# A change to a kernel

A Trainium2 kernel in raw Bass for eight cores. Each change is traced through the code before it is run; then its result is given, and at the end why.

## The inputs

From the reference program:

~~~python
kernel_name = 'mk_sandwich_d1_jaxref_4096_1839da'
def setup_inputs(seed: int = 0):
    np.random.seed(seed)
    _w = jnp.asarray
    def _L0_attn_setup():
        import math
        import jax, jax.numpy as jnp
        import numpy as np
        NUM_HEADS = 32
        HIDDEN = 4096
        HEAD_DIM = HIDDEN // NUM_HEADS
        NEG_INF = -1e+30
        def _alibi_slopes(n: int) -> jnp.ndarray:
            cp2 = 2 ** math.floor(math.log2(n))
            base = 2.0 ** (-2.0 ** (-(math.log2(cp2) - 3)))
            slopes = base ** np.arange(1, cp2 + 1, dtype=np.float64)
            if cp2 != n:
                extra_base = 2.0 ** (-2.0 ** (-(math.log2(2 * cp2) - 3)))
                rem = min(cp2, n - cp2)
                extra = extra_base ** np.arange(1, 1 + 2 * rem, 2, dtype=np.float64)
                slopes = np.concatenate([slopes, extra])
            return jnp.asarray(slopes, dtype=jnp.float32)
        key = jax.random.key(seed)
        k1, k2, k3 = jax.random.split(key, 3)
        B, S = (2, 2048)
        hidden_states = jax.random.normal(k1, (B, S, HIDDEN), dtype=jnp.float32)
        Wqkv = jax.random.normal(k2, (HIDDEN, NUM_HEADS * HEAD_DIM + 2 * HEAD_DIM), dtype=jnp.float32) * 0.02
        Wo = jax.random.normal(k3, (HIDDEN, HIDDEN), dtype=jnp.float32) * 0.02
        return {'hidden_states': hidden_states, 'Wqkv': Wqkv, 'Wo': Wo}
    _L0_attn_in = _L0_attn_setup()
    def _L0_ffn_setup():
        import jax, jax.numpy as jnp
        import numpy as np
        import math
        D = 4096
        TOKENS = (4, 2048)
        P = 0.8
        def conn_dense(kernel, x):
            w = jnp.where(kernel, jnp.asarray(1.0, x.dtype), jnp.asarray(-1.0, x.dtype))
            return x @ w
        def ei_dense(x, kernel, scale, p):
            in_dim = x.shape[-1]
            ne = round(in_dim * p)
            x_exc = x[..., :ne]
            x_inh = x[..., ne:]
            xx = jnp.concatenate([x_exc, -p / (1.0 - p) * x_inh], axis=-1)
            return scale * conn_dense(kernel, xx)
        key = jax.random.key(seed)
        ks = jax.random.split(key, 4)
        x = jax.random.normal(ks[0], (*TOKENS, D), dtype=jnp.float32)
        k0 = jax.random.bernoulli(ks[1], 0.5, (D, D))
        k1 = jax.random.bernoulli(ks[2], 0.5, (D, D))
        k2 = jax.random.bernoulli(ks[3], 0.5, (D, D))
        s = jnp.asarray(1.0 / math.sqrt(D), dtype=jnp.float32)
        return {'x': x, 'k0': k0, 's0': s, 'k1': k1, 's1': s, 'k2': k2, 's2': s}
    _L0_ffn_in = _L0_ffn_setup()
    _d = {
        "L0_attn_hidden_states": _L0_attn_in["hidden_states"],
        "L0_attn_Wqkv": _L0_attn_in["Wqkv"],
        "L0_attn_Wo": _L0_attn_in["Wo"],
        "L0_ffn_k0": _L0_ffn_in["k0"],
        "L0_ffn_s0": _L0_ffn_in["s0"],
        "L0_ffn_k1": _L0_ffn_in["k1"],
        "L0_ffn_s1": _L0_ffn_in["s1"],
        "L0_ffn_k2": _L0_ffn_in["k2"],
        "L0_ffn_s2": _L0_ffn_in["s2"],
    }
    _x0 = _d["L0_attn_hidden_states"]
    _d["L0_attn_hidden_states"] = jax.random.normal(jax.random.fold_in(jax.random.key(seed), 1), (8, 2048, 4096), dtype=_x0.dtype)
    del _x0
    return _d
~~~

## The kernel

This version passes the check below. Parts that the changes do not touch are left out, as marked.

~~~python
import math
import contextlib
import numpy as np
import ml_dtypes
import concourse.bass as bass
import concourse.mybir as mybir
from concourse.bass_utils import run_bass_kernel_spmd
F32 = mybir.dt.float32
BF16 = mybir.dt.bfloat16
U8 = mybir.dt.uint8
U32 = mybir.dt.uint32
F8 = mybir.dt.float8e4
AF = mybir.ActivationFunctionType
ALU = mybir.AluOpType
D = 4096
S = 2048
# ... lines 17 to 19 left out
TB = 512
# ... lines 21 to 30 left out
ROT = (0, 1, 7)
G3 = ((0, 1), (2, 3), (4, 5))
KIB = 512
# ... lines 34 to 48 stand in the diff
    return [float(np.float32(base ** (h + 1))) for h in range(NH)]
SLOPES = _slopes()
def _tier(h):
# ... lines 52 to 58 left out
def _subtiles(h, qq, kt):
    qs = max(0, kt * 128 - qq * 512)
# ... lines 61 to 83 left out
ORDER = [("qkv", 0), ("wo", 0),
         ("qkv", 1), ("f1", 0), ("f2", 0), ("f3", 0), ("wo", 1),
         ("qkv", 2), ("f1", 1), ("f2", 1), ("f3", 1), ("wo", 2),
# ... lines 87 to 108 stand in the diff
for _st in ORDER:
    if _st in LN_AT:
        LNI[LN_AT[_st]] = len(LNI)
XUSE = [(0, 0, tl) for tl in range(4)]
for _st in ORDER:
    if _st in LN2_AT:
        XUSE += [(2, LN2_AT[_st], tl) for tl in LN_ORDER[2]]
    if _st in LN_AT:
        _k, _i = LN_AT[_st]
        XUSE += [(_k, _i, tl) for tl in LN_ORDER[_k]]
XUSE += [(2, 3, tl) for tl in range(4)]
XI = {use: n for n, use in enumerate(XUSE)}
N1 = {use: n for n, use in enumerate([x for x in XUSE if x[0] == 1])}
N2 = {use: n for n, use in enumerate([x for x in XUSE if x[0] == 2])}
X_POOL = ([(1, 3, tl) for tl in LN_ORDER[1]]
          + [(2, 2, tl) for tl in range(4)] + [(2, 3, tl) for tl in range(4)])
# ... lines 125 to 131 stand in the diff
_use = {}
for _st in ORDER:
    for _m in range(NPIECES[_st]):
        _key = (1 if _st[0] in ("qkv", "wo") else 0, (BASE[_st] + _m) % NS)
        _use[_key] = _use.get(_key, 0) + 1
# ... lines 137 to 143 left out
for _st in ORDER:
# ... lines 145 to 148 left out
    if _st in LN2_AT:
        RQ["f", LN2_AT[_st]] = len(RQ)
    if _st in LN_AT:
        _k, _i = LN_AT[_st]
# ... lines 153 to 155 left out
def zrow(kind, i, tl):
    return 4 * LNI[kind, i] + LN_ORDER[kind].index(tl)
# ... lines 158 to 161 left out
def y_off(i, tl):
    if i == 0:
        return Y0[tl]
    return h_base(i) + (tl % 2) * HP + (2 + 2 * (tl // 2)) * SLOT
# ... lines 166 to 172 left out
ATT_TAIL = 7
def att_due(i):
    out = {}
# ... lines 176 to 182 stand in the diff
        m = j * 890 // (n + ATT_TAIL)
        out.setdefault((m // per, m % per), []).append(j)
    return out
ATT_BASE = {}
_j = 0
for _i in range(4):
    ATT_BASE[_i] = _j
# ... lines 190 to 196 stand in the diff
        return [6 + 6 * n for n in range(4)], [4 + 6 * n for n in range(4)]
    if stage[0] == "qkv":
        return [7 + 7 * n for n in range(4)], [5 + 7 * n for n in range(4)]
    return [6 + 6 * n for n in range(4)], [4 + 6 * n for n in range(4)]
def build_program():
    nc = bass.Bass("TRN2", target_bir_lowering=False)
    x_h = nc.dram_tensor("x", [S, D], F32, kind="ExternalInput").ap()
    wq_h = nc.dram_tensor("wq", [34, 128, D], F32, kind="ExternalInput").ap()
    wo_h = nc.dram_tensor("wo", [32, 128, D], F32, kind="ExternalInput").ap()
# ... lines 206 to 214 left out
    x1_h = nc.dram_tensor("x1sp", [S, D], F32, kind="Internal").ap()
# ... lines 216 to 221 left out
    def sbt(name, shape, dt):
        return ctx.enter_context(nc.sbuf_tensor(name, shape, dt))
    big = sbt("big", [128, 144 * KIB], BF16)
# ... lines 225 to 227 left out
    xf = sbt("xf", [128, D], F32)
# ... lines 229 to 244 left out
    rsy = sbt("rsy", [128, 4], F32)
# ... lines 246 to 252 left out
    pb = [ctx.enter_context(nc.psum_tensor(f"pb{n}", [128, 512], F32))
# ... lines 254 to 256 left out
    def sem(name):
        return ctx.enter_context(nc.semaphore(name))
# ... lines 259 to 262 left out
    sPc = sem("sPc")
    sEvA = sem("sEvA")
# ... lines 265 to 278 left out
    sRs = sem("sRs")
    sZN = sem("sZN")
    sTr = sem("sTr")
# ... lines 282 to 287 stand in the diff
    sOUT = [[sem("sOUTS0"), sem("sOUTS1")], [sem("sOUTP0"), sem("sOUTP1")]]
    sWB = [sem(f"sWB{n}") for n in range(NS)]
    sRaw = [sem(f"sRaw{n}") for n in range(4)]
# ... lines 291 to 307 left out
    def piece(n):
        return ring[:, (n % NS) * 1024:(n % NS) * 1024 + 1024]
    def piece8(n):
# ... lines 311 to 323 stand in the diff
            :, :, slot * SLOT + c * 128:slot * SLOT + (c + 1) * 128]
    def op_tile(base, slot, hp, c):
        lo = base + hp * HP + slot * SLOT + c * 128
        return big[:, lo:lo + 128]
    def op_half(base, slot, hp):
        lo = base + hp * HP + slot * SLOT
        return big[:, lo:lo + SLOT]
    def ytm(i, tl, lo, hi):
        return big[:, y_off(i, tl) + lo:y_off(i, tl) + hi]
# ... lines 333 to 343 stand in the diff
            slot = (0, 3)[tl // 2] if r < 2 else (1, 2)[tl // 2]
            lo = h_base(i) + (tl % 2) * HP + slot * SLOT + (r % 2) * 1024
# ... lines 346 to 352 stand in the diff
    def raw(u):
        return big[:, RAW[u % 4]:RAW[u % 4] + 4 * KIB].bitcast(U32)
    def code(u):
        return big[:, CODE[u % 4]:CODE[u % 4] + 4 * KIB].bitcast(U32)
# ... lines 357 to 377 left out
        def wait_ge(self, s, v):
            if v > self.seen.get(id(s), 0):
                self.seen[id(s)] = v
                self.e.wait_ge(s, v)
    def w8_unit(u, lo, hi):
# ... lines 383 to 387 left out
                uu // 8, :, (uu % 8) // 2]
        at = (uu % 2) * 1024
# ... lines 390 to 398 stand in the diff
                    ).then_inc(sRaw[u % 4], 16)
    def code_store(e, u):
# ... lines 401 to 418 left out
    def x_load(e, use):
        kind, i, tl = use
        u = XI[use]
        r0 = i * TB + tl * 128
        src = x1_h if kind == 2 else x_h
        for hf in range(2):
# ... lines 425 to 441 stand in the diff
        for hf in range(2):
            if kind == 1:
                e.wait_ge(sX1, 2 * N1[use] + hf + 1)
                e.dma_start(out=x1_h[r0:r0 + 128, hf * 2048:(hf + 1) * 2048],
                            in_=xf[:, hf * 2048:(hf + 1) * 2048]
                            ).then_inc(sX1S[x_queue(use)][hf], 16)
            if kind == 2:
                e.wait_ge(sO2, 2 * N2[use] + hf + 1)
                e.dma_start(out=out_h[r0:r0 + 128, hf * 2048:(hf + 1) * 2048],
                            in_=row(use)[:, hf * 2048:(hf + 1) * 2048]
                            ).then_inc(sOUT[x_queue(use)][hf], 16)
    with ctx:
        with nc.Block() as blk:
            @blk.sync
            def _(sy):
                for dst, src in ((idt[:], id_h), (onr[:], onr_h),
                                 (tri[:], tri_h), (cs[:], cs_h), (eb[:], eb_h),
                                 (sv1[:], sv_h)):
                    sy.dma_start(out=dst, in_=src).then_inc(sCon, 16)
            @blk.tensor
            def _(t):
# ... lines 463 to 466 left out
            def _(v):
# ... lines 468 to 476 left out
        with nc.Block() as blk:
            @blk.gpsimd
            def _(gp):
                gw = Once(gp)
                def ring_load(stage):
                    kind, i = stage
                    for m in range(NPIECES[stage]):
                        n = BASE[stage] + m
                        p, q = m // 4, m % 4
                        if kind == "qkv":
                            src = (wqb_h if i else wq_h)[QKV_ORDER[p]]
                        else:
                            src = (wob_h if i else wo_h)[p]
                            if i:
                                gw.wait_ge(sCpO[p // 8], 16 * 8)
                        if stage == ("qkv", 1) and m % 16 == 15:
                            copy(m // 16)
                        if n >= NS:
                            gw.wait_ge(sPc, n - NS + 1)
                            if n - NS < BACK:
                                gp.wait_ge(sWB[n % NS], 16 * back_count(n - NS))
                        gp.dma_start(out=piece(n), in_=src[:, q * 1024:(q + 1) * 1024]
                                     ).then_inc(sW[1][n % NS], 16)
                def copy(c):
                    gp.dma_start(out=wob_h[c], in_=wo_h[c]).then_inc(sCpO[c // 8], 16)
                ring_load(("qkv", 0))
                ring_load(("wo", 0))
                written_back(gp, BACK)
                ring_load(("qkv", 1))
                for u in range(N_UNITS):
                    raw_load(gp, u)
                    if u >= 4 and u % 3 == 1 and u < 76:
                        copy(8 + (u - 4) // 3)
                ring_load(("wo", 1))
                ring_load(("qkv", 2))
                ring_load(("wo", 2))
                ring_load(("qkv", 3))
                ring_load(("wo", 3))
                for use in X_POOL[:8]:
                    x_load(gp, use)
                    x_store(gp, use)
                for use in X_POOL[8:]:
                    if use == (2, 3, 3):
                        gw.wait_ge(sPc, BASE["f3", 3])
# ... lines 521 to 523 left out
                for hf in range(2):
                    gp.wait_ge(sOUT[0][hf], 16 * 8)
                    gp.wait_ge(sOUT[1][hf], 16 * 8)
            @blk.sync
            def _(sy):
                sw = Once(sy)
                def ring_load(stage):
                    kind, i = stage
                    layer = FFN.index(kind)
                    for m in range(112):
                        n = BASE[stage] + m
                        sw.wait_ge(sPc, n - NS + 1)
# ... lines 536 to 541 left out
                def write_back(stage, p):
                    dst = wqb_h[QKV_ORDER[p]]
                    for q in range(4):
                        n = BASE[stage] + 4 * p + q
                        sy.wait_ge(sW[1][n % NS], 16 * LAND[n][1])
                        sy.dma_start(out=dst[:, q * 1024:(q + 1) * 1024],
                                     in_=piece(n)).then_inc(sWB[n % NS], 16)
                for tl in range(4):
                    for hf in range(2):
                        sy.dma_start(
                            out=row((0, 0, tl))[:, hf * 2048:(hf + 1) * 2048],
# ... lines 553 to 569 stand in the diff
                    made_store(sy, u)
                    if u + 2 < N_UNITS:
                        code_store(sy, u + 2)
                    if u == N_UNITS - 12:
                        x_load(sy, (2, 0, 0))
# ... lines 575 to 590 left out
            def _(t):
                tw = Once(t)
                free = {}
                def bank(b):
                    if b in free:
                        tw.wait_ge(*free[b])
                    return pb[b]
                def landed(n):
                    tw.wait_ge(sW[LAND[n][0]][n % NS], 16 * LAND[n][1])
                def pv(i, j):
                    h, kt = att_steps(i)[j]
                    qs, wd, _ = _subtiles(h, i, kt)
                    g = ATT_BASE[i] + j
                    hh = i * NH + h
                    tw.wait_ge(sEXP, g + 1)
# ... lines 606 to 621 left out
                def back(i, h):
                    hh = i * NH + h
                    tw.wait_ge(sATe, 2 * hh + 2)
# ... lines 625 to 629 left out
                def att(i, j):
                    steps = att_steps(i)
                    n = len(steps)
                    if 2 <= j < n + 2:
                        pv(i, j - 2)
                    if 5 <= j < n + 5 and steps[j - 5][1] == 4 * i + 3:
                        back(i, steps[j - 5][0])
                    if j >= n:
                        return
# ... lines 639 to 649 stand in the diff
                    L = zrow(kind, i, tl)
                    tw.wait_ge(sZN, L + 1)
                    src = zn(kind, i, tl)
                    for r in quarters:
# ... lines 654 to 659 left out
                        m.then_inc(sTr, 1)
                        free[b] = (sTev, 4 * L + r + 1)
                def beside(stage, p, r):
                    if stage in LN_AT:
                        kind, i = LN_AT[stage]
# ... lines 665 to 674 stand in the diff
                                landed(BASE[stage] + 4 * p + q)
                            for tl in range(4):
                                for c in range(32):
# ... lines 678 to 708 stand in the diff
                        for g in range(4):
                            p = 4 * s + g
                            if s == 0:
                                tw.wait_ge(sATv, i * NH + 8 * (g + 1))
                            for tl in range(4):
# ... lines 714 to 716 left out
                                for ii in range(8):
                                    c = g * 8 + ii
                                    n = BASE[stage] + 4 * p + ii // 2
                                    if ii % 2 == 0:
# ... lines 721 to 727 stand in the diff
                                        m.then_inc(sPc, 1)
                                if g == 3:
                                    free[b] = (sEvA, EVAB[stage] + 4 * s + tl + 1)
                                beside(stage, p, tl)
                def ready(stage, k, c, q0):
                    if q0 is None:
                        return
                    if k == 0 and c == 0:
                        tw.wait_ge(sOp, 3 * (q0 + 12) + 3)
                    if k == 0 and c > 12:
                        tw.wait_ge(sOp, 3 * (q0 + c) + 1)
                    if k == 1 and c == 14:
                        tw.wait_ge(sOp, 3 * (q0 + 14) + 3)
                    if k == 1 and c == 15:
                        tw.wait_ge(sOp, 3 * (q0 + 15) + 2)
                    if k == 2 and c == 15:
                        tw.wait_ge(sOp, 3 * (q0 + 15) + 3)
                def hidden(stage, src, q0, due, ai, off):
                    for p in range(16):
                        q = QB[stage] + p
                        a, b, g = (ROT[(q + x) % 3] for x in range(3))
                        for k in range(7):
# ... lines 750 to 753 left out
                            elif k == 3:
                                tw.wait_ge(sM2, q + 1)
                            else:
                                tw.wait_ge(sVd, 6 * q + (1, 2, 3)[k - 4])
                            landed(n)
                            for c in range(16):
# ... lines 760 to 767 left out
                                if c == 15:
                                    m.then_inc(sPc, 1)
# ... lines 770 to 870 left out
                due, ai = {}, None
                for stage in ORDER:
                    kind, i = stage
                    if kind == "qkv":
                        tw.wait_ge(sTev, 16 * (LNI[0, i] + 1))
# ... lines 876 to 879 left out
                    elif stage == ("f1", 0):
                        tw.wait_ge(sTev, 4 * (zrow(1, 0, 3) + 1))
# ... lines 882 to 886 left out
                    elif kind == "f1":
                        tw.wait_ge(sSum, 2 * i)
                        ai = ATT_AT.get(stage)
                        due = att_due(ai) if ai else {}
# ... lines 891 to 898 left out
            def _(v):
                vw = Once(v)
                def codes(u):
                    vw.wait_ge(sRaw[u % 4], 16 * (u // 4 + 1))
                    if u == 0:
                        vw.wait_ge(sTr, 4 * (zrow(1, 0, 3) + 1))
                    if u >= 4:
                        vw.wait_ge(sUsed, u - 3)
                        vw.wait_ge(sCSt[u % 4], 16 * (u // 4))
# ... lines 908 to 910 left out
                def unit_sums(u):
                    r = raw(u)
# ... lines 913 to 919 stand in the diff
                                    r4[:, 0:1, :].broadcast_to([128, 3, 256]),
                                    ALU.bitwise_xor)
# ... lines 922 to 950 left out
                def plain_out(tile):
                    layer, p = tile // 32, tile % 32 // 2
                    vw.wait_ge(sUsed, 2 * (tile // 2) + 2)
# ... lines 954 to 962 left out
                def plain_stats(j, b):
                    vw.wait_ge(sY0, 8 * j + b + 1)
# ... lines 965 to 975 left out
                def normalise(use):
                    kind, i, tl = use
                    L = zrow(*use)
                    vw.wait_ge(sRs, RQ["x", kind, i, tl] + 1)
                    if L > 1:
                        vw.wait_ge(sTr, 4 * (L - 1))
                    v.tensor_scalar(zn(kind, i, tl), row(use), mvx[:, L % 2, 0:1],
# ... lines 983 to 990 stand in the diff
                def ln0(i):
                    for tl in LN_ORDER[0]:
                        use = (0, i, tl)
                        landed_row(use)
                        row_stats(use)
                        yield
                        normalise(use)
                        yield
# ... lines 999 to 1006 left out
                def ln1(i):
                    vw.wait_ge(sRs, RQ["y", i] + 1)
                    v.scalar_tensor_tensor(c1[:, i, :], mvy[:, :, 0], -1.0,
                                           rsy[:, :], ALU.mult, ALU.mult)
                    for n, tl in enumerate(LN_ORDER[1]):
                        use = (1, i, tl)
# ... lines 1013 to 1021 stand in the diff
                        row_stats(use)
                        yield
                        normalise(use)
                        yield
                        if n == 2 and i > 0:
                            vw.wait_ge(sTev, 4 * (zrow(1, i, 2) + 1))
                            sums(i, 0)
                            yield
                    if i > 0:
                        vw.wait_ge(sTev, 4 * (zrow(1, i, 3) + 1))
                        sums(i, 1)
                        yield
                def ln2(i):
                    vw.wait_ge(sRs, RQ["f", i] + 1)
# ... lines 1036 to 1044 left out
                    for tl in range(4):
                        use = (2, i, tl)
                        for hf in range(2):
                            if i == 3:
                                vw.wait_ge(sEnd[tl], 32)
                            else:
                                vw.wait_ge(sXL[x_queue(use)][hf], 16 * x_count(use))
                            lo, hi = hf * 2048, (hf + 1) * 2048
                            part = row(use)[:, lo:hi]
# ... lines 1054 to 1065 left out
                def att_side(i, j):
                    steps = att_steps(i)
                    n = len(steps)
                    if j < n:
                        h, kt = steps[j]
                        g = ATT_BASE[i] + j
                        if kt >= 4 * i:
                            vw.wait_ge(sST, g + 1)
# ... lines 1074 to 1076 left out
                    if 2 <= j < n + 2 and steps[j - 2][1] in (4 * i + 1, 4 * i + 3):
# ... lines 1078 to 1080 left out
                        vw.wait_ge(sPV, ATT_BASE[i] + j - 1)
                        if hh >= 2:
                            vw.wait_ge(sAT, hh - 1)
                        v.reciprocal(rec[:, 2 * z:2 * z + 2], pb[PV0 + z][:, 128::256])
                        v.drain()
                        for x in range(2):
                            m = v.tensor_scalar(
                                AN[:, hh % 2, 2 * z + x, :],
                                pb[PV0 + z][:, 256 * x:256 * x + 128],
                                rec[:, 2 * z + x:2 * z + x + 1], None, ALU.mult)
                        m.then_inc(sATe, 1)
                    if 6 <= j < n + 6 and steps[j - 6][1] == 4 * i + 3:
# ... lines 1093 to 1099 stand in the diff
                    layer = FFN.index(stage[0])
                    a, b, g = (ROT[(q + x) % 3] for x in range(3))
                    s2, s8 = svec[:, 4 + layer:5 + layer], svec[:, 7 + layer:8 + layer]
# ... lines 1103 to 1107 left out
                    vw.wait_ge(sPc, BASE[stage] + 7 * p + k + 1)
                    if k == 1:
                        vw.wait_ge(sM2, q + 1)
                        v.tensor_tensor(e, half(b), e, ALU.add).then_inc(sVd, 1)
                    if k == 2:
                        vw.wait_ge(sVd, 6 * q + 1)
# ... lines 1114 to 1118 left out
                    if k == 4:
                        vw.wait_ge(sVd, 6 * q + 3)
# ... lines 1121 to 1147 left out
                def last(i, j, k):
# ... lines 1149 to 1152 left out
                    lo, hi = j * 512, j * 512 + 512
                    if k == 0:
                        return
                    vw.wait_ge(sPc, BASE[stage] + 28 * j + 4 * k + 4)
                    for r in range(2):
                        ps = pb[bks[r]][:, :]
                        e, e2, f = (t512(n, r) for n in range(3))
                        if k == 1:
                            vw.wait_ge(sM23, 2 * jj + r + 1)
                            v.tensor_tensor(e, ps, e, ALU.add).then_inc(sV3, 1)
                        if k == 2:
                            vw.wait_ge(sV3, 12 * jj + r + 1)
                            v.tensor_tensor(e2, ps, e, ALU.subtract).then_inc(sV3, 1)
# ... lines 1166 to 1169 left out
                        if k == 4:
                            vw.wait_ge(sV3, 12 * jj + 2 + r + 1)
                            v.tensor_tensor(e2, ps, e2, ALU.add)
                            v.tensor_copy(y3tm(i, 2 + r, lo, hi), ps).then_inc(sV3, 1)
                        if k == 5:
                            vw.wait_ge(sV3, 12 * jj + 4 + r + 1)
                            v.tensor_tensor(y3tm(i, r, lo, hi), ps, f, ALU.add
                                            ).then_inc(sV3, 1)
                        if k == 6:
                            vw.wait_ge(sV3, 12 * jj + 6 + r + 1)
                            v.tensor_tensor(y3tm(i, 2 + r, 2048 + lo, 2048 + hi),
                                            ps, e2, ALU.add).then_inc(sV3, 1)
# ... lines 1182 to 1188 left out
                def slice_stats(stage, s):
                    for tl in range(4):
                        vw.wait_ge(sEvA, EVAB[stage] + 4 * s + tl + 1)
# ... lines 1192 to 1199 left out
                for _ in ln0(0):
                    pass
                due, ai = {}, None
                work = unit_work()
# ... lines 1204 to 1209 stand in the diff
                        for _ in ln1(0):
                            pass
                        codes(0)
                        codes(1)
                    elif kind in ("f1", "f2") and i == 0:
                        due = att_due(1)
                        for t in range(32):
                            tile = t if kind == "f1" else 32 + t
# ... lines 1218 to 1238 left out
                    elif kind in ("f1", "f2"):
                        if kind == "f1":
                            ai = ATT_AT.get(stage)
                            due = att_due(ai) if ai else {}
# ... lines 1243 to 1284 left out
            def _(s):
                sw = Once(s)
# ... lines 1287 to 1301 left out
                def t_evac(kind, i, tl):
                    L = zrow(kind, i, tl)
                    for r in range(4):
                        sw.wait_ge(sTr, 4 * L + r + 1)
                        s.activation(
                            t_dst(kind, i, tl, r).rearrange("p (c n) -> p c n", n=128),
                            pt[T0 + r % 2][:, :, :], AF.Identity).then_inc(sTev, 1)
# ... lines 1309 to 1314 left out
                def beside(stage, p):
                    if stage in LN_AT:
                        kind, i = LN_AT[stage]
                        for n, tl in enumerate(LN_ORDER[kind]):
                            if t_slots(stage)[1][n] == p:
                                rstd_row(kind, i, tl)
                def exps(i, j):
                    h, kt = att_steps(i)[j]
                    qs, wd, subs = _subtiles(h, i, kt)
                    g = ATT_BASE[i] + j
                    sw.wait_ge(sST, g + 1)
                    if kt >= 4 * i:
                        sw.wait_ge(sMSK, diag_count(i) + 4 * h + kt - 4 * i + 1)
                    if g >= 4:
                        sw.wait_ge(sPV, g - 3)
                    for off, w, delta in subs:
                        col = EB_COLS[h, delta]
                        m = s.activation(PT[:, g % 4, off:off + w],
                                         pb[S0 + g % 2][:, off:off + w],
                                         AF.Exp, bias=eb[:, col:col + 1], scale=SCALE)
                    m.then_inc(sEXP, 1)
                def plain_out(tile):
                    layer, p = tile // 32, tile % 32 // 2
                    sw.wait_ge(sHalf, tile // 2 + 1)
# ... lines 1339 to 1344 left out
                due, ai = {}, None
                for stage in ORDER:
# ... lines 1347 to 1357 stand in the diff
                                m = s.activation(KT[:, i * TB:(i + 1) * TB],
                                                 ps[:, :], AF.Identity)
                            elif p == 1:
                                m = s.activation(
                                    Vb[:, 4 * i:4 * i + 4, 0:128],
# ... lines 1363 to 1369 stand in the diff
                            beside(stage, p)
                        if i == 0:
                            for j in range(120, 128):
                                exps(0, j)
                    elif kind in ("f1", "f2") and i == 0:
                        due = att_due(1)
                        for t in range(32):
                            tile = t if kind == "f1" else 32 + t
# ... lines 1378 to 1383 left out
                    elif kind == "f3" and i == 0:
                        for j in range(4):
                            for b in range(8):
                                if b < 7:
                                    sw.wait_ge(sL0, 7 * j + b + 1)
                                else:
                                    sw.wait_ge(sUsed, 64 + 8 * j + 8)
                                o, tl = b // 4, b % 4
                                lo = (4 * o + j) * 512
                                s.activation(y3tm(0, tl, lo, lo + 512), pb[b][:, :],
                                             AF.Identity).then_inc(sY0, 1)
                        all_stored(s)
                    elif kind in ("f1", "f2"):
                        if kind == "f1":
                            ai = ATT_AT.get(stage)
                            due = att_due(ai) if ai else {}
# ... lines 1400 to 1402 left out
                        for m in range(112):
# ... lines 1404 to 1407 left out
                            if m % 7 == 0:
                                q = QB[stage] + m // 7
                                sw.wait_ge(sPc, BASE[stage] + m + 1)
# ... lines 1411 to 1442 left out
                for tl in range(4):
                    for hf in range(2):
                        part = row((2, 3, tl))[:, hf * 2048:(hf + 1) * 2048]
# ... lines 1446 to 1474 left out
def kernel(L0_attn_hidden_states, L0_attn_Wqkv, L0_attn_Wo,
# ... lines 1476 to 1478 left out
    wo = _by_slices(np.asarray(L0_attn_Wo, dtype=np.float32))
# ... lines 1480 to 1494 left out
~~~

## The check

Each version is built for the chip and then run in the instruction-level simulator with its race detector on. The run must end, and the outputs must be finite and agree with the reference within bounds. A version can fail by a data race, a semaphore race, a deadlock, NaN or inf, wrong values, a read of memory that it has not written, or a refusal by the build. The simulator fills memory that was never written with NaN and refuses most reads of bytes that still belong to an earlier tile.

## Change 1, to the kernel above

~~~diff
--- before.py
+++ after.py
@@ -34,15 +34,20 @@
 GA, GB, QO = 0, 56 * KIB, 112 * KIB
 XN = 56 * KIB
 G0 = 80 * KIB
-Y0 = (40 * KIB, 48 * KIB, 88 * KIB, 96 * KIB)
-RAW = (32 * KIB, 36 * KIB, 71 * KIB, 75 * KIB)
-CODE = tuple((40 + 4 * n) * KIB for n in range(4))
-MADE = tuple((56 + 5 * n) * KIB for n in range(3))
+Y0 = (48 * KIB, 56 * KIB, 64 * KIB, 72 * KIB)
+RAW = (48 * KIB, 52 * KIB, 64 * KIB, 68 * KIB)
+CODE = (56 * KIB, 60 * KIB, 72 * KIB, 76 * KIB)
+MADE = (32 * KIB, 37 * KIB, 42 * KIB)
+XN_AT = (48 * KIB, 80 * KIB, XN, XN)
+Q_AT = (0, QO, QO, QO)
+ALONE = 10
 HP = 28 * KIB
 SLOT = 4 * KIB
 SLOT_OF = (0, 2, 4, 1, 3, 6, 5)
 ZNO = (GA, GA + 28 * KIB)
-ROW_AT = (None, QO, QO + 16 * KIB, GA + 8 * KIB)
+ROW_AT = (None, QO, QO + 16 * KIB, GA + 16 * KIB)
+ROW_B = 32 * KIB
+ZN01 = (32 * KIB, 40 * KIB)
 END_AT = (None, QO, QO + 16 * KIB, GA + 32 * KIB)
 def _slopes():
     base = 2.0 ** (-2.0 ** (-(math.log2(32) - 3)))
@@ -87,22 +92,23 @@
          ("qkv", 3), ("f1", 2), ("f2", 2), ("wo", 3), ("f3", 2),
          ("f1", 3), ("f2", 3), ("f3", 3)]
 FFN = ("f1", "f2", "f3")
-LN_AT = {("wo", 0): (0, 1), ("qkv", 1): (1, 0), ("wo", 1): (0, 2),
+LN_AT = {("qkv", 0): (0, 1), ("qkv", 1): (1, 0), ("wo", 1): (0, 2),
          ("qkv", 2): (1, 1), ("wo", 2): (0, 3), ("qkv", 3): (1, 2),
          ("f3", 2): (1, 3)}
 LN2_AT = {("wo", 1): 0, ("wo", 2): 1, ("f1", 3): 2}
 ATT_AT = {("f1", 0): 1, ("f1", 1): 2, ("f1", 2): 3}
 QKV_ORDER = [32, 33] + list(range(32))
-NTILES = {"qkv": 34, "wo": 32}
-NPIECES = {(_k, _i): {"qkv": 136, "wo": 128}.get(_k, 112 if _i else 0)
-           for _k, _i in ORDER}
+TILES = {("qkv", 0): 34, ("qkv", 1): ALONE, ("qkv", 2): 34, ("qkv", 3): 34}
+NPIECES = {(_k, _i): {"qkv": 4 * TILES.get((_k, _i), 0), "wo": 128}.get(
+    _k, 112 if _i else 0) for _k, _i in ORDER}
 LN_ORDER = {0: (0, 1, 2, 3), 1: (0, 2, 1, 3), 2: (0, 1, 2, 3)}
 BASE, EVAB, QB, JB = {}, {}, {}, {}
 _n = _ea = _q = _j3 = 0
 for _st in ORDER:
     BASE[_st], EVAB[_st], QB[_st], JB[_st] = _n, _ea, _q, _j3
     _n += NPIECES[_st]
-    _ea += NTILES.get(_st[0], 0)
+    _ea += {"wo": 32, "qkv": TILES.get(_st, 0)}.get(_st[0], 0)
+    _ea += 34 - ALONE if _st == ("qkv", 0) else 0
     _q += 16 if _st[0] in ("f1", "f2") and _st[1] else 0
     _j3 += 4 if _st[0] == "f3" and _st[1] else 0
 LNI = {(0, 0): 0}
@@ -125,7 +131,7 @@
 def x_queue(use):
     return 1 if use in X_POOL else 0
 def x_count(use, kind=None):
-    same = [x for x in XUSE[4:] if x_queue(x) == x_queue(use)
+    same = [x for x in XUSE[12:] if x_queue(x) == x_queue(use)
             and kind in (None, x[0])]
     return same.index(use) + 1
 LAND = {}
@@ -176,7 +182,9 @@
     n = len(att_steps(i))
     if i == 0:
         for j in range(n - 8):
-            out.setdefault((4 + j // 4, 2 * (j % 4) + 1), []).append(j)
+            p = 4 + j // 4
+            e = 2 * (j % 4) + 1 if p < ALONE else 4 * (j % 4) + 3
+            out.setdefault((p, e), []).append(j)
         return out
     per = 14 if i == 1 else 4
     for j in range(n + ATT_TAIL):
@@ -190,7 +198,17 @@
     _j += len(att_steps(_i))
 def diag_count(i):
     return sum(NH * 4 for _ in range(i))
+def q_done(i, p):
+    if i == 0 and p >= ALONE:
+        return EVAB["qkv", 0] + 2 * p - ALONE + 1
+    if i == 1 and p >= ALONE:
+        return EVAB["qkv", 0] + 2 * p - ALONE + 2
+    return EVAB["qkv", i] + p + 1
 def t_slots(stage):
+    if stage == ("qkv", 0):
+        return [3, 4, 5, 6], [2, 3, 4, 5]
+    if stage == ("qkv", 1):
+        return [3, 5, 7, 9], [1, 3, 5, 7]
     if stage[0] == "wo":
         if stage in LN2_AT:
             return [15 + 5 * n for n in range(4)], [13 + 5 * n for n in range(4)]
@@ -282,6 +300,9 @@
     sTev = sem("sTev")
     sXL = [[sem("sXLS0"), sem("sXLS1")], [sem("sXLP0"), sem("sXLP1")]]
     sRow = [sem(f"sRow{n}") for n in range(4)]
+    sRowL = [sem("sRowL0"), sem("sRowL1")]
+    sRowS = [sem("sRowS0"), sem("sRowS1")]
+    sQ0 = sem("sQ0")
     sX1 = sem("sX1")
     sX1S = [[sem("sX1SS0"), sem("sX1SS1")], [sem("sX1SP0"), sem("sX1SP1")]]
     sO2 = sem("sO2")
@@ -311,13 +332,13 @@
         return ring8[:, (n % NS) * 2048:(n % NS) * 2048 + 2048]
     def pieceu(n):
         return ringu[:, (n % NS) * 2048:(n % NS) * 2048 + 2048]
-    def qf(h):
-        return big[:, QO + h * TB:QO + (h + 1) * TB]
-    def xn_moving(c):
-        return big[:, XN:XN + 4 * D].rearrange("p (t f) -> p t f", t=4)[
+    def qf(i, h):
+        return big[:, Q_AT[i] + h * TB:Q_AT[i] + (h + 1) * TB]
+    def xn_moving(i, c):
+        return big[:, XN_AT[i]:XN_AT[i] + 4 * D].rearrange("p (t f) -> p t f", t=4)[
             :, :, c * 128:(c + 1) * 128]
-    def xn_tile(tl, c):
-        lo = XN + tl * D + c * 128
+    def xn_tile(i, tl, c):
+        lo = XN_AT[i] + tl * D + c * 128
         return big[:, lo:lo + 128]
     def op_moving(base, slot, c):
         return big[:, base:base + 2 * HP].rearrange("p (h x) -> p h x", h=2)[
@@ -333,11 +354,11 @@
     def y3tm(i, tl, lo, hi):
         return big[:, y3_off(i, tl) + lo:y3_off(i, tl) + hi]
     def zn(kind, i, tl):
-        lo = ZNO[tl % 2] if kind == 0 else y_off(i, tl)
+        lo = (ZN01 if i < 2 else ZNO)[tl % 2] if kind == 0 else y_off(i, tl)
         return big[:, lo:lo + D]
     def t_dst(kind, i, tl, r):
         if kind == 0:
-            lo = XN + tl * D + r * 1024
+            lo = XN_AT[i] + tl * D + r * 1024
         elif i == 0:
             lo = tl * D + r * 1024
         else:
@@ -346,7 +367,9 @@
         return big[:, lo:lo + 1024]
     def row(use):
         kind, i, tl = use
-        if (kind, i) in ((0, 0), (2, 3)) and tl:
+        if (kind, i) == (1, 0) and LN_ORDER[1].index(tl) % 2:
+            return big[:, ROW_B:ROW_B + 2 * D].bitcast(F32)
+        if (kind, i) in ((0, 0), (0, 1), (2, 3)) and tl:
             lo = (ROW_AT if kind == 0 else END_AT)[tl]
             return big[:, lo:lo + 2 * D].bitcast(F32)
         return xf[:, :]
@@ -390,9 +413,9 @@
         return rows[lo:hi, :, at:at + 1024].rearrange("k p f -> p k f")
     def raw_load(e, u):
         if u == 0:
-            e.wait_ge(sTr, 4 * (zrow(0, 1, 3) + 1))
+            e.wait_ge(sTr, 4 * (zrow(1, 0, LN_ORDER[1][0]) + 1))
         if u == 2:
-            e.wait_ge(sPc, BASE["f1", 0])
+            e.wait_ge(sTr, 4 * (zrow(1, 0, LN_ORDER[1][1]) + 1))
         if u >= 4:
             e.wait_ge(sMade, u - 3)
         e.dma_start(out=raw(u).bitcast(U8), in_=k_h[u // 32][u % 32]
@@ -425,17 +448,39 @@
             before = XUSE[u - 1]
             if before[0] < 2:
                 e.wait_ge(sZN, zrow(*before) + 1)
-            if before[0] == 1:
+            if before == (1, 0, LN_ORDER[1][3]):
+                e.wait_ge(sRowS[0], 64)
+                e.wait_ge(sRowS[1], 64)
+            elif before[0] == 1:
                 e.wait_ge(sX1S[x_queue(before)][hf], 16 * x_count(before, 1))
             if before[0] == 2 and before[1] < 3:
                 e.wait_ge(sOUT[x_queue(before)][hf], 16 * x_count(before, 2))
-            if kind == 2:
+            if kind == 2 and i > 0:
                 spill = (1, i, tl)
                 e.wait_ge(sX1S[x_queue(spill)][hf], 16 * x_count(spill, 1))
             e.dma_start(out=row(use)[:, hf * 2048:(hf + 1) * 2048],
                         in_=src[r0:r0 + 128, hf * 2048:(hf + 1) * 2048]
                         ).then_inc(sEnd[tl] if (kind, i) == (2, 3)
                                    else sXL[x_queue(use)][hf], 16)
+    def x1_load(e, n):
+        tl = LN_ORDER[1][n]
+        if n == 0:
+            e.wait_ge(sZN, zrow(0, 1, 0) + 1)
+        if n == 1:
+            e.wait_ge(sTr, 4 * (zrow(0, 1, 3) + 1))
+        if n > 1:
+            e.wait_ge(sRowS[n % 2], 32)
+        for hf in range(2):
+            e.dma_start(out=row((1, 0, tl))[:, hf * 2048:(hf + 1) * 2048],
+                        in_=x_h[tl * 128:tl * 128 + 128, hf * 2048:(hf + 1) * 2048]
+                        ).then_inc(sRowL[n % 2], 16)
+    def x1_store(e, n):
+        tl = LN_ORDER[1][n]
+        for hf in range(2):
+            e.wait_ge(sX1, 2 * N1[1, 0, tl] + hf + 1)
+            e.dma_start(out=x1_h[tl * 128:tl * 128 + 128, hf * 2048:(hf + 1) * 2048],
+                        in_=row((1, 0, tl))[:, hf * 2048:(hf + 1) * 2048]
+                        ).then_inc(sRowS[n % 2], 16)
     def x_store(e, use):
         kind, i, tl = use
         r0 = i * TB + tl * 128
@@ -553,17 +598,23 @@
                             in_=x_h[tl * 128:tl * 128 + 128,
                                     hf * 2048:(hf + 1) * 2048]
                             ).then_inc(sRow[tl], 16)
+                for tl in range(4):
+                    sy.wait_ge(sZN, zrow(0, 0, tl) + 1)
+                    for hf in range(2):
+                        sy.dma_start(
+                            out=row((0, 1, tl))[:, hf * 2048:(hf + 1) * 2048],
+                            in_=x_h[TB + tl * 128:TB + tl * 128 + 128,
+                                    hf * 2048:(hf + 1) * 2048]
+                            ).then_inc(sRow[tl], 16)
                 for p in range(34):
                     write_back(("qkv", 0), p)
-                    if p == 5:
-                        x_load(sy, (0, 1, 0))
-                for tl in range(1, 4):
-                    x_load(sy, (0, 1, tl))
-                x_load(sy, (1, 0, LN_ORDER[1][0]))
-                for n, tl in enumerate(LN_ORDER[1]):
-                    x_store(sy, (1, 0, tl))
-                    if n < 3:
-                        x_load(sy, (1, 0, LN_ORDER[1][n + 1]))
+                    if p == 20:
+                        x1_load(sy, 0)
+                        x1_load(sy, 1)
+                for n in range(4):
+                    x1_store(sy, n)
+                    if n < 2:
+                        x1_load(sy, n + 2)
                 code_store(sy, 0)
                 code_store(sy, 1)
                 for u in range(N_UNITS):
@@ -639,11 +690,11 @@
                     h, kt = steps[j]
                     qs, wd, _ = _subtiles(h, i, kt)
                     g = ATT_BASE[i] + j
-                    tw.wait_ge(sEvA, EVAB["qkv", i] + 2 + h + 1)
+                    tw.wait_ge(sEvA, q_done(i, h + 2))
                     bank(S0 + g % 2)
                     t.matmul(pb[S0 + g % 2][:, 0:wd],
                              KT[:, kt * 128:(kt + 1) * 128],
-                             qf(h)[:, qs:TB],
+                             qf(i, h)[:, qs:TB],
                              start=True, stop=True).then_inc(sST, 1)
                     free[S0 + g % 2] = (sEXP, g + 1)
                 def transposes(kind, i, tl, quarters=range(4)):
@@ -665,10 +716,30 @@
                         for n, slot in enumerate(t_slots(stage)[0]):
                             if slot == p:
                                 transposes(kind, i, LN_ORDER[kind][n], (r,))
+                def q_tile(stage, p, i, b, due, e0):
+                    out = pb[b][:, :].rearrange("p (t n) -> p t n", t=4)
+                    for c in range(32):
+                        n = BASE[stage] + 4 * p + c // 8
+                        if c % 8 == 0:
+                            landed(n)
+                        m = t.matmul(out,
+                                     piece(n)[:, (c % 8) * 128:(c % 8 + 1) * 128],
+                                     xn_moving(i, c),
+                                     start=(c == 0), stop=(c == 31))
+                        if stage == ("qkv", 0) and p >= ALONE and i == 0:
+                            if c == 31:
+                                m.then_inc(sQ0, 1)
+                        elif c % 8 == 7:
+                            m.then_inc(sPc, 1)
+                        if c % 4 == 3:
+                            for j in due.get((p, e0 + c // 4), []):
+                                att(0, j)
+                        if c % 8 == 7:
+                            beside(stage, p, c // 8)
                 def qkv(i, due):
                     stage = ("qkv", i)
-                    for p in range(34):
-                        b = p % 2
+                    for p in range(TILES[stage]):
+                        b = 0 if i == 0 and p >= ALONE else p % 2
                         bank(b)
                         if p == 1:
                             for q in range(4):
@@ -678,31 +749,20 @@
                                     n = BASE[stage] + 4 * p + c // 8
                                     m = t.matmul(
                                         pb[b][:, tl * 128:(tl + 1) * 128],
-                                        xn_tile(tl, c),
+                                        xn_tile(i, tl, c),
                                         piece(n)[:, (c % 8) * 128:(c % 8 + 1) * 128],
                                         start=(c == 0), stop=(c == 31))
                                     if tl == 3 and c % 8 == 7:
                                         m.then_inc(sPc, 1)
                         else:
-                            out = pb[b][:, :].rearrange("p (t n) -> p t n", t=4)
-                            for c in range(32):
-                                n = BASE[stage] + 4 * p + c // 8
-                                if c % 8 == 0:
-                                    landed(n)
-                                m = t.matmul(out,
-                                             piece(n)[:, (c % 8) * 128:(c % 8 + 1) * 128],
-                                             xn_moving(c),
-                                             start=(c == 0), stop=(c == 31))
-                                if c % 8 == 7:
-                                    m.then_inc(sPc, 1)
-                                if c % 4 == 3 and c < 31:
-                                    for j in due.get((p, c // 4), []):
-                                        att(0, j)
-                                if c % 8 == 7:
-                                    beside(stage, p, c // 8)
-                        for j in due.get((p, 7), []):
-                            att(0, j)
-                        free[b] = (sEvA, EVAB[stage] + p + 1)
+                            q_tile(stage, p, i, b, due, 0)
+                        free[b] = (sEvA, q_done(i, p))
+                        if i == 0 and p >= ALONE:
+                            if p == ALONE:
+                                tw.wait_ge(sTev, 4 * (zrow(0, 1, 3) + 1))
+                            bank(1)
+                            q_tile(stage, p, 1, 1, due, 8)
+                            free[1] = (sEvA, q_done(1, p))
                 def wo(i):
                     stage = ("wo", i)
                     for s in range(8):
@@ -721,7 +781,7 @@
                                         landed(n)
                                     m = t.matmul(
                                         pb[b][:, :],
-                                        qf(c)[:, tl * 128:tl * 128 + 128],
+                                        qf(i, c)[:, tl * 128:tl * 128 + 128],
                                         piece(n)[:, (ii % 2) * 512:(ii % 2 + 1) * 512],
                                         start=(c == 0), stop=(c == 31))
                                     if tl == 3 and ii % 2 == 1:
@@ -913,7 +973,7 @@
                     r4 = r.rearrange("p (n f) -> p n f", n=4)
                     o5 = made(u).rearrange("p (n f) -> p n f", n=5)
                     if u == 0:
-                        vw.wait_ge(sPc, BASE["f1", 0])
+                        vw.wait_ge(sRowS[1], 64)
                     if u >= 3:
                         vw.wait_ge(sMSt[u % 3], 16 * (u // 3))
                     v.tensor_tensor(o5[:, 0:5:2, :], r4[:, 1:4, :],
@@ -983,8 +1043,11 @@
                                     rsx[:, L % 2:L % 2 + 1],
                                     ALU.subtract, ALU.mult).then_inc(sZN, 1)
                 def landed_row(use):
-                    if XI[use] < 4:
-                        vw.wait_ge(sRow[use[2]], 32)
+                    if use[0] == 0 and use[1] < 2:
+                        vw.wait_ge(sRow[use[2]], 32 * use[1] + 32)
+                    elif use[:2] == (1, 0):
+                        n = LN_ORDER[1].index(use[2])
+                        vw.wait_ge(sRowL[n % 2], 32 * (n // 2) + 32)
                     else:
                         for hf in range(2):
                             vw.wait_ge(sXL[x_queue(use)][hf], 16 * x_count(use))
@@ -1013,9 +1076,10 @@
                         landed_row(use)
                         for hf in range(2):
                             lo, hi = hf * 2048, (hf + 1) * 2048
+                            part = row(use)[:, lo:hi]
                             v.scalar_tensor_tensor(
-                                xf[:, lo:hi], ytm(i, tl, lo, hi),
-                                rsy[:, tl:tl + 1], xf[:, lo:hi],
+                                part, ytm(i, tl, lo, hi),
+                                rsy[:, tl:tl + 1], part,
                                 ALU.mult, ALU.add).then_inc(sX1, 1)
                         v.drain()
                         yield
@@ -1093,7 +1157,7 @@
                         h = steps[j - 6][0]
                         vw.wait_ge(sAT, i * NH + h + 1)
                         v.tensor_copy(
-                            qf(h).rearrange("p (t n) -> p t n", t=4),
+                            qf(i, h).rearrange("p (t n) -> p t n", t=4),
                             pt[AT0][:, 0:4, :]).then_inc(sATv, 1)
                 def hidden(stage, dst, p, k):
                     q = QB[stage] + p
@@ -1204,6 +1268,8 @@
                 for stage in ORDER:
                     kind, i = stage
                     if kind == "qkv" and i == 0:
+                        for _ in ln0(1):
+                            pass
                         for j in range(128 + ATT_TAIL):
                             att_side(0, j)
                     elif kind == "qkv" and i == 1:
@@ -1347,11 +1413,22 @@
                     kind, i = stage
                     if kind == "qkv":
                         due = att_due(0) if i == 0 else {}
-                        for p in range(34):
+                        for p in range(TILES[stage]):
                             for e in range(8):
                                 for j in due.get((p, e), []):
                                     exps(0, j)
                             turned(stage, p)
+                            if i == 0 and p >= ALONE:
+                                sw.wait_ge(sQ0, p - ALONE + 1)
+                                s.activation(qf(0, p - 2), pb[0][:, :], AF.Identity
+                                             ).then_inc(sEvA, 1)
+                                for e in range(8, 16):
+                                    for j in due.get((p, e), []):
+                                        exps(0, j)
+                                sw.wait_ge(sPc, BASE[stage] + 4 * p + 4)
+                                s.activation(qf(1, p - 2), pb[1][:, :], AF.Identity
+                                             ).then_inc(sEvA, 1)
+                                continue
                             sw.wait_ge(sPc, BASE[stage] + 4 * p + 4)
                             ps = pb[p % 2]
                             if p == 0:
@@ -1363,7 +1440,7 @@
                                     ps[:, :].rearrange("p (a b) -> p a b", b=128),
                                     AF.Identity)
                             else:
-                                m = s.activation(qf(p - 2), ps[:, :], AF.Identity)
+                                m = s.activation(qf(i, p - 2), ps[:, :], AF.Identity)
                             m.then_inc(sEvA, 1)
                             if p == 0 and i > 0:
                                 rstd(("y", i - 1), mvy[:, :, 1], rsy[:, :])
~~~

### Trace

1. The hunks in order.
 - Layout: `Y0`, `RAW`, `CODE`, `MADE` and `ROW_AT[3]` move. `XN_AT`, `Q_AT`, `ALONE = 10`, `ROW_B` and `ZN01` are new.
 - Schedule: `LN_AT` runs (0,1) inside ("qkv",0) instead of ("wo",0). `TILES` cuts ("qkv",1) to 10 tiles, and `EVAB` grows by 24 after ("qkv",0).
 - `x_count` skips 12 uses. `att_due(0)` uses e up to 15 for p >= 10. `q_done` is new, and `t_slots` gets its own lists for ("qkv",0) and ("qkv",1).
 - New semaphores `sRowL`, `sRowS`, `sQ0`. `qf`, `xn_moving`, `xn_tile`, `zn`, `t_dst` and `row` take the new addresses.
 - `raw_load`, `x_load`, `x1_load`, `x1_store` and the sync queue change their loads, stores and waits.
 - PE: `q_tile` and a second Q tile in bank 1 for block 1. DVE: `landed_row`, `ln1` on `part`, `ln0(1)` before `att_side`. ACT: two evacuations per p >= 10.

2. Addresses, in KIB units. Q of block 0 is 0..32, zn buffers 32..40 and 40..48, XN of block 0 48..80, XN of block 1 80..112, Q of block 1 112..144. Rows (0,·,1) and (0,·,2) are 112..128 and 128..144, and row 3 is 16..32.
 Does an early Q write hit a live row? `qf(0, p - 2)` for p = 2..9 covers 0..8, clear of 16..32. `qf(0,16)` comes at p = 18, and `qf(1,8)`, at 120, comes at p = 10 after bank 1's matmul. At p = 10 the PE passes `tw.wait_ge(sTev, 4 * (zrow(0, 1, 3) + 1))`, which follows the transposes and so the normalises of all four rows. That closes the overlap.

3. Counters for evacuation. p = 10, block 0: `EVAB + 20 - 10 + 1` = EVAB + 11; block 1: EVAB + 12; p = 33: EVAB + 57 and EVAB + 58. The total is 34 + 24 = 58, as `_ea` adds. For ("qkv",0) each piece gets one `sPc`, since the i = 0 pass of p >= 10 increments `sQ0` instead and the i = 1 pass `sPc`. Both counts agree.

4. Row loads for (0,1). Sync waits `sZN` of (0,0,tl) and then adds 32 to `sRow[tl]`; `landed_row` waits 32·1 + 32 = 64. The earlier load of 32 has already been consumed by the normalise whose `sZN` gates the new one. This holds for tl = 0 through 3.

5. Is there a cycle where `ln0(1)` meets attention inside ("qkv",0)? DVE now runs `for _ in ln0(1): pass` to its end before the first `att_side(0, 0)`. For each tl that generator calls `normalise`, which has `vw.wait_ge(sRs, RQ["x", kind, i, tl] + 1)`. The value comes from ACT's `rstd_row`, called in `beside(stage, p)` at the slots `[2, 3, 4, 5]`.
 First trips: tl = 0, L = 4, rstd at p = 2; `sTr >= 12` is met by block 0's transposes (the wo-independent start of qkv waits `sTev` 16). The row's transposes follow at p = 3. tl = 1, L = 5: rstd at p = 3, `sTr >= 16`, met. tl = 2, L = 6: rstd only at p = 4, `sTr >= 20`, met by the p = 3 transposes. tl = 3: rstd at p = 5, `sTr >= 24`, met by p = 4's.

6. ACT's order at one p is: first the loop `for e in range(8): for j in due.get((p, e), []): exps(0, j)`, then `turned`, then the evacuation, and `beside(stage, p)` last. `att_due(0)` puts j = 0 at p = 4 + 0 = 4, e = 2·0 + 1 = 1. So at p = 4 `exps(0, 0)` comes before `rstd_row` for n = 2.
 `exps(0, 0)`: i = 0, so `kt >= 4 * i` is true for every kt, and it executes `sw.wait_ge(sMSK, diag_count(i) + 4 * h + kt - 4 * i + 1)`. `diag_count(0)` is 0, so the target is at least 1.

7. Who raises `sMSK`? The printed consumer side is `att_side` on DVE: `if kt >= 4 * i: vw.wait_ge(sST, g + 1)`, followed by left-out lines 1074 to 1076, where the mask work belongs. The increment itself is left out. The scores sit in PSUM bank `S0 + g % 2`; the Trainium skill's PSUM page says GpSimd and DMA cannot touch PSUM, ACT is the waiter, and PE would have no reason to wait on `sST` for its own result. The printed shape therefore leaves DVE's `att_side` as the producer.

8. Putting 5 to 7 together. PE at p = 4 issues `att(0, 0)`: `q_done(0, 2)` = EVAB + 3, which ACT gave at p = 2, so `sST` rises. ACT at p = 4 stops in `exps(0, 0)` on `sMSK >= 1`. DVE is in `ln0(1)` at tl = 2, waiting for the third rstd of (0,1), which ACT would issue only in `beside` after that `exps`. DVE cannot reach `att_side(0, 0)`, and ACT cannot reach `beside` at p = 4. The two engines hold each other.
 Can another engine break it? `rstd_row` is called for (0,1) only from `beside` through `LN_AT`, and an engine's stream runs in program order; the skill's PSUM page calls the ScalarE and VectorE queues strict FIFO. The `yield`s in `ln0` do not interleave anything, since the loop body is `pass`. In the older code (0,1) sat beside ("wo",0) and `att_side` had no such block before it, so this dependence is new.

9. A correction to the scope of step 5: tl = 3 at p = 5 would stop the same way even if tl = 2 passed, because the j = 0..3 exponentials all stand at p = 4, ahead of p = 5.

10. Remaining places: `x1_load`. For n = 2 the load rewrites `xf` after `e.wait_ge(sRowS[n % 2], 32)`, the finished store of x1 row 0. That store waits only for `sX1`. `normalise((1, 0, LN_ORDER[1][0]))` reads `row(use)` = `xf` later on DVE and increments `sZN`, which `x1_load` does not wait on for n > 1. The removed path through `x_load` had `e.wait_ge(sZN, zrow(*before) + 1)`. For n = 3, `ROW_B` stands the same way against the second row's normalise. No printed line orders these, so this is an open write-after-read race, yet it lies in ("qkv",1).

11. `raw_load` u = 0 writes 48..52 after the transposes of the first (1,0) row, whose zn is `Y0[0]` = 48..56; u = 2 writes 64..68 after the second row, tl = 2, at `Y0[2]` = 64..72. The pairs match. `unit_sums` for u = 0 writes `MADE[0]` at 32..37 after `sRowS[1] >= 64`, the end of the stores out of `ROW_B`.

12. Weighing. The cycle of step 8 lies in the first stage, at tile 4, and depends on no timing; only the left-out `sMSK` increment is inferred. The race of step 10 lies a stage later, behind the cycle. The forecast is that the run stops with ACT waiting on `sMSK` and DVE on `sRs`: a deadlock, with the data race as second choice.

Verdict before the run: it deadlocks (chance of passing: 4 in 100).

### Result

The version deadlocked.

~~~text
DeadlockException: Deadlock detected!
simulate(): machine quiescent with 5 timeline(s) still parked — deadlock:
  Core 0: ACT waits for DVE, DVE waits for ACT.
  Core 0: ACT is stuck at I-51192 (EventSemaphore, just before kernel.py:1398): sMSK (Sem132) is 0 and must be >= 1. DVE I-43109 (TensorTensor, kernel.py:1138) would add 1, but comes 18 instructions after I-43091, where DVE is stuck; 511 more instructions would add to it.
  Core 0: DVE is stuck at I-43091 (EventSemaphore, just before kernel.py:1042): sRs (Sem139) is 6 and must be >= 7. ACT I-51232 (Activation, kernel.py:1362) would add 1, but comes 40 instructions after I-51192, where ACT is stuck; 33 more instructions would add to it.
  Core 0: PL is stuck at I-151 (EventSemaphore, just before kernel.py:543): sPc (Sem123) is 19 and must be >= 20. PE I-5894 (Matmult, kernel.py:725) would add 1, but comes 23 instructions after I-5871, where PE is stuck; 1948 more instructions would add to it.
  Core 0: SP is stuck at I-2561 (EventSemaphore, just before kernel.py:592): sWP9 (Sem122) is 32 and must be >= 48. PL I-153 (DMACopy, kernel.py:543) would add 16, but comes 2 instructions after I-151, where PL is stuck; 92 more instructions would add to it.
  Core 0: PE is stuck at I-5871 (EventSemaphore, just before kernel.py:662): sEXP (Sem133) is 0 and must be >= 1. ACT I-51200 (Activation, kernel.py:1398) would add 1, but comes 8 instructions after I-51192, where ACT is stuck; 1279 more instructions would add to it.
~~~

## Trying a fix

Step 8 found the cycle: ACT holds at sMSK >= 1, DVE at sRs >= 7. Moving `rstd_row` alone would likely meet a second cycle at p = 4: T0 evacuation follows `exps(0, 3)`, while PE transposes precede `att(0, 3)`. Block 0's attention must start at p = 7, after all four rows.

~~~diff
--- before.py
+++ after.py
@@ -183,6 +183,6 @@
     if i == 0:
         for j in range(n - 8):
-            p = 4 + j // 4
-            e = 2 * (j % 4) + 1 if p < ALONE else 4 * (j % 4) + 3
+            p, k = (7 + j // 5, j % 5) if j < 60 else (4 + j // 4, j % 4)
+            e = k + 3 if p < ALONE else 3 * k + 3
             out.setdefault((p, e), []).append(j)
         return out
@@ -471,4 +471,5 @@
         if n > 1:
             e.wait_ge(sRowS[n % 2], 32)
+            e.wait_ge(sZN, zrow(1, 0, LN_ORDER[1][n - 2]) + 1)
         for hf in range(2):
             e.dma_start(out=row((1, 0, tl))[:, hf * 2048:(hf + 1) * 2048],
@@ -535,6 +536,6 @@
                             if i:
                                 gw.wait_ge(sCpO[p // 8], 16 * 8)
-                        if stage == ("qkv", 1) and m % 16 == 15:
-                            copy(m // 16)
+                        if stage == ("qkv", 1) and m % 5 == 4:
+                            copy(m // 5)
                         if n >= NS:
                             gw.wait_ge(sPc, n - NS + 1)
~~~

Five steps per tile reach the old schedule at j = 60, p = 19, so all 120 steps end by p = 33 and no Q tile is read early. The `sZN` wait closes step 10's race. With 40 pieces in ("qkv", 1), `m % 16` made two of eight `wob_h` copies, starving `sCpO[0]`; `m % 5` makes eight. Left-out users of the moved buffers remain the main risk. Chance of passing: 52 in 100.

The patched version passed the check.

The run confirms the three edits together; none was tested alone, and the patched version was not run on a chip. It cures the cycle and keeps the second Q tile and the shortened ("qkv", 1). It gives up attention beside tiles 4 to 6. "must start at p = 7" is too strong: with T0 evacuated quarter by quarter between the `exps`, a start at p = 6 could also do. The T0 cycle rests on the left-out bodies of `turned` and `transposes`, and no run showed it.

## Why change 1 failed

The deciding rule comes from the code: each engine runs its own stream in order, and a blocking wait holds all that follows. The skill's PSUM page calls the ScalarE and VectorE queues strict FIFO, so a chip would hang too (not run). Before the change, the rows of (0, 1) were handled beside ("wo", 0), so nothing of them stood before the first `att_side(0, 0)` on DVE.

The trace in hindsight. The forecast was right, by the real cause. Step 8 decided it, joining steps 5 to 7. Step 7 guessed from left-out lines that DVE raises `sMSK`, and step 5 took ACT's `rstd_row`, whose body is left out, as the source of `sRs`; the message confirms both. Step 12 is therefore false in "only the left-out `sMSK` increment is inferred": two were. It also puts the race of step 10 "a stage later", but `ORDER` has ("wo", 0) between ("qkv", 0) and ("qkv", 1), so it lies two stages later. The failing run stopped before that race; the patched version orders each reload behind the normalise with a wait on `sZN`. The trace missed a further fault behind the cycle: with ("qkv", 1) cut to 40 pieces, `m % 16 == 15` holds only at m = 15 and 31, so copies 2 to 7 are issued nowhere in the printed code, and the wait on `sCpO[0]` for 16 * 8 in ("wo", 1) could not be met. The patched version issues copies 0 to 7 with `m % 5 == 4`. No run showed either of these two faults by itself.

To carry over. When a side task is moved into another stage and run to its end on one engine, list for each of its waits the slot where the partner engine raises it, and check that no earlier instruction in that partner's stream waits, directly or through a third engine, for something the first engine does only afterwards.
